# A change to a kernel

A Trainium2 kernel in raw Bass. Each change is traced through the code before it is run; then its result is given, and at the end why.

## The inputs

From the reference program:

~~~python
kernel_name = 'mk_recurrent_d1_jaxref_r4_19575c'
_drawn_inputs = setup_inputs
def setup_inputs(seed: int=0):
    np.random.seed(seed)
    _w = jnp.asarray
    def _L0_attn_setup():
        import jax, jax.numpy as jnp
        import numpy as np
        def soft_clamp(x, lo, hi, sharpness):
            c = (hi + lo) / 2.0
            r = (hi - lo) / 2.0
            xn = (x - c) / (r + 1e-08)
            return jnp.tanh(xn * sharpness) / sharpness * r + c
        key = jax.random.key(seed)
        ks = jax.random.split(key, 7)
        B, L, D, N = (2, 512, 256, 16)
        x = jax.random.normal(ks[0], (B, L, D), dtype=jnp.float32)
        Wdt = jax.random.normal(ks[1], (D, D), dtype=jnp.float32) * 0.02
        bdt = jnp.full((D,), -2.0, dtype=jnp.float32)
        WB = jax.random.normal(ks[2], (N, D), dtype=jnp.float32) * (1.0 / np.sqrt(D))
        WC = jax.random.normal(ks[3], (N, D), dtype=jnp.float32) * (1.0 / np.sqrt(D))
        A_log = jax.random.normal(ks[4], (D, N), dtype=jnp.float32) * 0.1
        Dp = jnp.full((D,), 0.1, dtype=jnp.float32)
        return {'x': x, 'Wdt': Wdt, 'bdt': bdt, 'WB': WB, 'WC': WC, 'A_log': A_log, 'Dp': Dp}
    _L0_attn_in = _L0_attn_setup()
    def _L0_ffn_setup():
        import jax, jax.numpy as jnp
        import numpy as np
        import math
        N_EXP = 8
        TOP_K = 2
        CAPACITY_FACTOR = 1.25
        def _capacity(num_tokens):
            cap = math.floor(TOP_K * CAPACITY_FACTOR * num_tokens / N_EXP)
            cap += cap % 2
            return int(cap)
        key = jax.random.key(seed)
        k1, k2, k3, k4 = jax.random.split(key, 4)
        B, C, d = (4, 256, 256)
        x = jax.random.normal(k1, (B, C, d), dtype=jnp.float32)
        w_g = jax.random.normal(k2, (d, N_EXP), dtype=jnp.float32) * 0.02
        c_fc = jax.random.normal(k3, (N_EXP, d, 4 * d), dtype=jnp.float32) * 0.02
        c_proj = jax.random.normal(k4, (N_EXP, 4 * d, d), dtype=jnp.float32) * 0.02
        return {'x': x, 'w_g': w_g, 'c_fc': c_fc, 'c_proj': c_proj}
    _L0_ffn_in = _L0_ffn_setup()
    _d = {'L0_attn_x': _L0_attn_in['x'], 'L0_attn_Wdt': _L0_attn_in['Wdt'], 'L0_attn_bdt': _L0_attn_in['bdt'], 'L0_attn_WB': _L0_attn_in['WB'], 'L0_attn_WC': _L0_attn_in['WC'], 'L0_attn_A_log': _L0_attn_in['A_log'], 'L0_attn_Dp': _L0_attn_in['Dp'], 'L0_ffn_w_g': _L0_ffn_in['w_g'], 'L0_ffn_c_fc': _L0_ffn_in['c_fc'], 'L0_ffn_c_proj': _L0_ffn_in['c_proj']}
    _x0 = _d['L0_attn_x']
    _d['L0_attn_x'] = jax.random.normal(jax.random.fold_in(jax.random.key(seed), 1), (4, 1024, 256), dtype=_x0.dtype)
    del _x0
    return _d
def setup_inputs(seed=0):
    import zlib
    import numpy as np
    out = dict(_drawn_inputs(seed))
    spreads = {'L0_attn_bdt': (-2.0, 0.6), 'L0_attn_Dp': (0.10000000149011612, 0.6)}
    factors = {'L0_attn_Wdt': 8.0, 'L0_attn_A_log': 8.0}
    for name, (base, spread) in spreads.items():
        noise = np.random.default_rng([zlib.crc32(name.encode()), seed]).standard_normal(out[name].shape)
        drawn = base * np.exp(spread * noise) if base else spread * noise
        out[name] = jnp.asarray(drawn.astype(out[name].dtype))
    for name, factor in factors.items():
        out[name] = (out[name] * factor).astype(out[name].dtype)
    return out
~~~

## The kernel

This version passes the check below. Parts that the changes do not touch are left out, as marked.

~~~python
import math
from contextlib import ExitStack
import concourse.bass as bass
from concourse import mybir
NB, NT, D, NS = 4, 1024, 256, 16
NE, CAP, FF = 8, 1280, 1024
P = 128
DH = D // P
TOK = NB * NT
TILES = TOK // P
CH = NT // P
HALF = 64
NHALF = NT // HALF
BLK = 16
NBLK = NT // BLK
BPB = P // BLK
QUAD = 4
QPB = BLK // QUAD
RING = 2 * BLK
SLOTS = NE * CAP
TS = 256
TPE = CAP // TS
SC = SLOTS // P
EC = CAP // P
YPAD = 2 * BLK
FC = FF // P
CLAMP = 20.0
DT_LO, DT_HI, SHARP = 0.001, 0.1, 0.5
DT_C, DT_R = (DT_HI + DT_LO) / 2, (DT_HI - DT_LO) / 2
DT_K = DT_R / SHARP
Z_TOP = 2.0
HALVES = NT // HALF
WIN = 2 * QUAD - 1
NG = NB * DH
PREP_BANKS = (4, 5)
CONSTS, CONSTS_A = 15, 12
PIECES = 16
CRING = 4 * HALF
def build(nc, x, wdtT, bdt, wb, wc, a_log, dpar, w_g, c_fc, c_proj, out):
    f32, bf16, i32 = mybir.dt.float32, mybir.dt.bfloat16, mybir.dt.int32
    ALU, ACT, AX = mybir.AluOpType, mybir.ActivationFunctionType, mybir.AxisListType
    ctx = ExitStack()
    span = lambda first, count: slice(first, first + count)
    with ctx:
        def sb(name, shape, dt=f32):
            return ctx.enter_context(nc.sbuf_tensor(name, shape, dt))
        def sem(name):
            return ctx.enter_context(nc.semaphore(name))
        xnd = nc.dram_tensor("xnd", (TOK, D), f32, kind="Internal").ap()
        xg = nc.dram_tensor("xg", (SLOTS + P, D), f32, kind="Internal").ap()
        yg = nc.dram_tensor("yg", (SLOTS + P, D), f32, kind="Internal").ap()
        xts = nc.dram_tensor("xts", (CH, P, DH, NB, P), f32, kind="Internal").ap()
        ys = nc.dram_tensor("ys", (NT + YPAD, NB, D), f32, kind="Internal").ap()
# ... lines 54 to 61 left out
        a16 = sb("a16", [P, DH * NS])
        be = sb("be", [P, NT, 2])
        ccol = sb("ccol", [P, CRING, DH])
        mv = sb("mv", [P, TILES, 2])
# ... lines 66 to 68 left out
        ARENA = 40816
        arena = sb("arena", [P, ARENA])
        at = [0]
        def take(n):
            at[0] += n
            assert at[0] <= ARENA, at[0]
            return arena[:, at[0] - n:at[0]]
        SD = NB * DH * HALF
        tanhb = take(2 * P * HALF).rearrange("p (f s t) -> p f s t", f=2, t=HALF)
        stage = take(2 * 2 * SD).rearrange("p (f w s) -> p f w s", f=2, w=2)
        da = take(RING * P).rearrange("p (t d) -> p t d", d=P)
# ... lines 80 to 106 left out
        prep_space = arena[:, prep_at:prep_at + NB * D]
        assert at[0] - prep_at >= NB * D
        dsb = take(DH)
        gflat = take(4 * NB * D)
# ... lines 111 to 113 left out
        dnat = gflat[:, 3 * NB * D:4 * NB * D].rearrange("p (f s) -> p f s", f=2)
        xnat = tanhb[:, 1].rearrange("p s t -> p (s t)").rearrange("p (b i d) -> p b i d", b=NB, i=CH)
        xnT = arena[:, 18432:26624].rearrange("p (i k b t) -> p i k b t", i=CH, k=DH, b=NB)
        at2 = [hr_at + RING * P + BLK * NG * WIN]
        def lay(n):
            at2[0] += n
            assert at2[0] <= hr_at + RING * P + BLK * NG * WIN + DH * TS + FC * TS + 2 * D, at2[0]
            return arena[:, at2[0] - n:at2[0]]
        wg_sb = lay(DH * 32).rearrange("p (k m) -> p k m", k=DH)
# ... lines 123 to 125 left out
        JT = TILES
# ... lines 127 to 131 left out
        ohf = wp.rearrange("p k d -> p (k d)")[:, 0:512].rearrange("p (e k j) -> p e k j", e=NE, k=2)
        tot = wp.rearrange("p k d -> p (k d)")[:, 512:1024].rearrange("p (e k j) -> p e k j", e=NE, k=2)
        inc = wp.rearrange("p k d -> p (k d)")[:, 1024:1536].rearrange("p (e k j) -> p e k j", e=NE, k=2)
        keepm = wp.rearrange("p k d -> p (k d)")[:, 1536:2048].rearrange("p (e k j) -> p e k j", e=NE, k=2)
        lows = lay(P)
        top = lay(2 * JT).rearrange("p (k j) -> p k j", k=2)
        eix = lay(2 * JT).rearrange("p (k j) -> p k j", k=2)
        rank = lay(2 * JT).rearrange("p (k j) -> p k j", k=2)
        keep = lay(2 * JT).rearrange("p (k j) -> p k j", k=2)
        rowid_i = lay(2 * JT).bitcast(i32).rearrange("p (k j) -> p k j", k=2)
        rowid = lay(2 * JT).rearrange("p (k j) -> p k j", k=2)
        nowhere = lay(1)
        pw = lay(4 * JT).rearrange("p (k j) -> p k j", k=4)
        alog = lay(DH * NS)
        rows_of = lambda a: a.rearrange("p (j d) -> p j d", d=D)
        homes = [(0, rows_of(wf.rearrange("p k f -> p (k f)"))), (8, rows_of(wp.rearrange("p k d -> p (k d)"))),
                 (16, rows_of(hid.rearrange("p k s -> p (k s)"))), (24, rows_of(xt.rearrange("p k s -> p (k s)"))),
                 (26, yrow), (28, xrow[:, :, :]), (30, rows_of(wf.rearrange("p k f -> p (k f)"))[:, 0:2])]
        home_of = lambda j: max(n for n, (first, _) in enumerate(homes) if first <= j)
        by_chunk = "p (i b d) -> p i b d"
        flat = lambda a: a.rearrange("p k d -> p (k d)")
        xl = tanhb[:, 0].rearrange("p s t -> p (s t)").rearrange(by_chunk, i=CH, b=NB)
        yl = tanhb[:, 1].rearrange("p s t -> p (s t)").rearrange(by_chunk, i=CH, b=NB)
        pair_in = [flat(wf).rearrange(by_chunk, i=2, b=NB), flat(wp).rearrange(by_chunk, i=2, b=NB), gtail[:, 0:2]]
        on_hid = flat(hid).rearrange(by_chunk, i=2, b=NB)
        on_stage = stage[:, 0].rearrange("p w s -> p (w s)").rearrange("p (b d) -> p b d", b=NB)
        gate = [gtail[:, 2], prep_space.rearrange("p (b d) -> p b d", b=NB), on_hid[:, 0], on_hid[:, 1], on_stage] + [pair_in[i % 3][:, 0] for i in range(5, CH)]
        diag = [xt.rearrange("p k s -> p (k s)").rearrange("p (w m) -> p w m", w=4),
                yrow.rearrange("p c d -> p (c d)").rearrange("p (w m) -> p w m", w=4)]
        ps = [ctx.enter_context(nc.psum_tensor(f"ps{i}", [P, 512], f32)) for i in range(8)]
        ld_x = [sem(f"ld_x{k}") for k in range(CH)]
        ld_w = sem("ld_w")
        ld_v = sem("ld_v")
        memz = sem("memz")
        padz = sem("padz")
        moe_zero = sem("moe_zero")
        consts = sem("consts")
        picks = sem("picks")
        ld_a = sem("ld_a")
        rest_done = sem("rest_done")
        stat_chain = sem("stat_chain")
        stat_ready = sem("stat_ready")
        rstd_ready = sem("rstd_ready")
        xn_ready = sem("xn_ready")
        xt_ps = sem("xt_ps")
        xt_sb = sem("xt_sb")
        z_ps = sem("z_ps")
        z_used = sem("z_used")
        act_chain = sem("act_chain")
# ... lines 181 to 218 left out
        ac_ready = sem("ac_ready")
        ta_ps = sem("ta_ps")
        da_done = sem("da_done")
        tu_ps = sem("tu_ps")
# ... lines 223 to 231 left out
        decay_ready = sem("decay_ready")
        y_out = sem("y_out")
        xrow_in = sem("xrow_in")
        xt_tp = sem("xt_tp")
# ... lines 236 to 243 left out
        g_in = [sem(f"g_in{k}") for k in range(3)]
        x_in = [sem(f"x_in{k}") for k in range(CH)]
        y_in = [sem(f"y_in{k}") for k in range(CH)]
        dg_ready = sem("dg_ready")
        comb_ps = sem("comb_ps")
        silu_done = sem("silu_done")
        f_mul = sem("f_mul")
        o_ready = sem("o_ready")
        o_out = sem("o_out")
        xn_tok = x.rearrange("b (i p) d -> p b i d", p=P)
        ys_tok = ys[YPAD:].rearrange("(i p) b d -> p i b d", p=P)
        out_tok = out.rearrange("b (i p) d -> p b i d", p=P)
        work = []
        for m in range(NE):
            work += [("turn", m * TPE, 0, 1)]
            for i in range(m * TPE, (m + 1) * TPE):
                work += [("up", i, j, 4) for j in range(FC // 2)]
                work += [("turn", i + 1, 0, 1)] if (i + 1) % TPE else []
                work += [("down", i, c, 8) for c in range(2)]
        QUADS, MOE_AT, MOE_QUADS, COMBINE_AT, LAST_HALF = NT // QUAD, 41, 230, 237, 240
# ... lines 264 to 266 left out
        for w in work:
            by_quad[MOE_AT + (n + w[3] // 2) * (MOE_QUADS - MOE_AT) // total].append(w)
            n += w[3]
        assert not any(by_quad[MOE_QUADS:])
        SEND_AT, FETCH_AT = 16, 930
        at_step = {SEND_AT + 2 * n: ("send", n) for n in range(2 * TILES)}
        at_step.update({FETCH_AT + n: ("fetch", n) for n in range(2 * TILES)})
        moved = [[] for _ in range(NBLK)]
        for qd, items in enumerate(by_quad):
            moved[qd // QPB] += [(kind, i) for kind, i, j, _ in items if kind == "turn" or (kind == "down" and j == 1)]
        first_up = {next(q for q, items in enumerate(by_quad) if ("up", m * TPE, 0, 4) in items) // QPB: m for m in range(NE)}
        assert len(first_up) == NE
        def source(h):
            if h < 2:
                return xnT[:, 0, :, :, h * HALF:(h + 1) * HALF]
            return xch[:, h // 2 % 2, :, :, h % 2 * HALF:(h % 2 + 1) * HALF]
        delayed = sorted(k + 1 for k in at_step)
        input_at, norm_at = {}, {}
        for h in range(2, HALVES):
            for table, pieces, lo_, hi_ in ((input_at, PIECES, (4 * h - 6) * BLK + 13, (4 * h - 4) * BLK), (norm_at, 2, (4 * h - 2) * BLK, (4 * h - 1) * BLK)):
                free_ = [k for k in delayed if k not in at_step and lo_ <= k < hi_ and k not in input_at and k not in norm_at]
                spare = [k for k in range(lo_, hi_) if k not in free_ and k not in input_at and k not in norm_at]
                chosen = sorted((free_ + spare)[:pieces])
                assert len(chosen) == pieces, (h, lo_, hi_)
                for c, k in enumerate(chosen):
                    table[k] = (h, c)
        block = ctx.enter_context(nc.Block())
        @block.sync
        def _(sp):
            for i in range(CH):
                sp.dma_start(xnat[:, :, i, :], xn_tok[:, :, i, :]).then_inc(ld_x[i], 16)
                if i == 0:
                    sp.dma_start(wdt_sb, wdtT.rearrange("(k p) m -> p k m", p=P)).then_inc(ld_w, 16)
            sp.wait_ge(memz, 1)
            sp.dma_start(yg[SLOTS:SLOTS + P, :], zeros[:, 0:D]).then_inc(padz, 16)
            def clear(i):
                sp.dma_start(xg[i * NT:(i + 1) * NT, :].rearrange("(r p) d -> p r d", p=P),
                             zeros[:, 0:D].unsqueeze(1).broadcast_to([P, CH, D])).then_inc(moe_zero, 16)
            clear(0)
            clear(1)
            for i in range(CH):
                sp.wait_ge(xn_ready, i + 1)
                sp.dma_start(xnd.rearrange("(b i p) d -> p b i d", p=P, i=CH)[:, :, i, :], xnat[:, :, i, :]).then_inc(xn_out, 16)
                if i >= 1:
                    sp.wait_ge(xt_sb, i + 1)
                    sp.dma_start(xts[i], xnT[:, i]).then_inc(xT_out, 16)
            def load_chunk(i):
                sp.dma_start(xch[:, i % 2], xts[i]).then_inc(xch_in[i % 2], 16)
            sp.wait_ge(xT_out, 16 * (CH - 1))
            load_chunk(1)
            def load_rows(n):
                first, home = homes[n]
                count = home.shape[1]
                sp.dma_start(home, xnd[first * P:(first + count) * P, :].rearrange("(j p) d -> p j d", p=P)).then_inc(tile_in[n], 16)
            sp.wait_ge(padz, 16)
            sp.sem_inc(y_out, 1)
            for i in range(2, SLOTS // NT):
                clear(i)
            sp.wait_ge(xn_out, 16 * CH)
# ... lines 326 to 329 left out
            def store_y(n, at):
                sp.wait_ge(y_sb, n + 1)
                sp.dma_start(ys[at, :, :].rearrange("t b (k d) -> (t b k) d", k=DH), ysb).then_inc(y_out, 16)
            def move_rows(kind, i):
                if kind == "turn" and i == 0:
                    sp.wait_ge(sent, 16 * 2 * TILES)
                    sp.dma_start(xrow[:, :, :], xg[0:TS, :].rearrange("(c p) d -> p c d", p=P)).then_inc(xrow_in, 16)
                if kind == "turn" and i + 1 < NE * TPE:
                    sp.wait_ge(xt_tp, i + 1)
                    sp.dma_start(xrow[:, :, :], xg[(i + 1) * TS:(i + 2) * TS, :].rearrange("(c p) d -> p c d", p=P)).then_inc(xrow_in, 16)
                if kind == "down":
                    sp.wait_ge(ye_sb, i + 2)
                    sp.dma_start(yg[i * TS:(i + 1) * TS, :].rearrange("(c p) d -> p c d", p=P), yrow).then_inc(ye_out, 16)
            for blk in range(NBLK):
                if blk in first_up:
                    m = first_up[blk]
                    if m == 0:
                        sp.wait_ge(sent, 16 * 2 * TILES)
                    sp.wait_ge(mm1_ps, m * (TPE * FC // 2) + 1)
                    sp.dma_start(wf, c_fc[m].rearrange("(k p) f -> p k f", p=P)).then_inc(wf_in, 16)
                    sp.wait_ge(mm2_ps, m * (TPE * 2) + 1)
                    sp.dma_start(wp, c_proj[m].rearrange("(k p) d -> p k d", p=P)).then_inc(wp_in, 16)
                if blk % 8 == 2 and blk // 8 + 2 < CH:
                    i = blk // 8 + 2
                    if i >= 3:
                        sp.wait_ge(du_ready, PIECES * 2 * (i - 1))
                    if i >= 2:
                        sp.wait_ge(bc_ps, 2 * (i - 1))
                        sp.wait_ge(dn_ready, 2 * (i - 1))
                    load_chunk(i)
                store_y(blk, span(blk * BLK, BLK))
                if blk == 3:
                    sp.wait_ge(sent, 16 * 4)
                    load_rows(6)
                for kind, i in moved[blk]:
                    move_rows(kind, i)
                if blk == NBLK - 2:
                    sp.wait_ge(ta_ps, LAST_HALF + 1)
                    for i in range(CH):
                        sp.dma_start(xl[:, i], xn_tok[:, :, i, :]).then_inc(x_in[i], 16)
            sp.wait_ge(ta_ps, NT // QUAD + 1)
            for i in range(CH - 1):
                sp.wait_ge(y_out, 16 * (i * BPB + BPB + 2) + 1)
                sp.dma_start(yl[:, i], ys_tok[:, i]).then_inc(y_in[i], 16)
            store_y(NBLK, slice(NBLK * BLK, (NBLK + 1) * BLK))
            store_y(NBLK + 1, slice((NBLK + 1) * BLK, (NBLK + 2) * BLK))
            sp.wait_ge(y_out, 16 * (NBLK + 2) + 1)
            sp.dma_start(yl[:, CH - 1], ys_tok[:, CH - 1]).then_inc(y_in[CH - 1], 16)
            for i in range(CH):
                sp.wait_ge(o_ready, i + 1)
                sp.dma_start(out_tok[:, :, i, :], xl[:, i]).then_inc(o_out, 16)
            sp.wait_ge(o_out, 16 * CH)
            sp.wait_ge(xn_out, 16 * CH)
        @block.gpsimd
        def _(pool):
            g = nc.gpsimd
            n = [0]
            def made(ins):
                n[0] += 1
                ins.then_inc(consts, 1)
            g.memset(wc_sb, 0.0).then_inc(wc_zero, 1)
            g.memset(wg_sb, 0.0).then_inc(wg_zero, 1)
            g.memset(zeros[:, :], 0.0).then_inc(memz, 1)
            made(g.memset(ident[:, :], 0.0))
            made(g.memset(ones[:, :], 1.0))
            g.memset(pick[:, :, :], 0.0).then_inc(picks, 1)
            made(g.memset(bsum[:, :], 0.5))
            made(g.memset(neghalf[:, :], -0.5))
            made(g.memset(dtbias[:, :], -DT_C * SHARP / (DT_R + 1e-8)))
            made(g.memset(lows, 1.0))
            made(g.memset(keepm, 1.0))
            made(g.memset(ccol[:, CRING - BLK:CRING, :], 0.0))
# ... lines 402 to 405 left out
            made(g.affine_select(out=ident[:, :], in_=ident[:, :], compare_op=ALU.not_equal, fill=1.0, base=0,
                                 pattern=[[-1, P]], channel_multiplier=1))
            assert n[0] == CONSTS_A, n[0]
            q4 = bsum[:, :].rearrange("p (b c) -> p b c", b=NB)
            rs = rstd[:, :].rearrange("p (b i) -> p b i", b=NB)
            for i in range(CH):
                pool.wait_ge(stat_ready, i + 1)
                g.tensor_tensor(rs[:, :, i], vare[:, i, :], neghalf[:, :], ALU.pow).then_inc(rstd_ready, 1)
                if i == 1:
# ... lines 415 to 419 left out
                    made(g.affine_select(out=q4, in_=q4, compare_op=ALU.is_ge, fill=0.0, base=31,
                                         pattern=[[32, NB], [0, 32]], channel_multiplier=-1))
                    assert n[0] == CONSTS, n[0]
                if 2 <= i < 6:
                    pk = pick[:, span((i - 2) * QUAD, QUAD), :].rearrange("p t (g n) -> p t g n", g=NG)
                    if i == 2:
                        pool.wait_ge(picks, 1)
                    g.affine_select(out=pk, in_=pk, compare_op=ALU.not_equal, fill=1.0, base=-NG * QUAD * (i - 2),
                                    pattern=[[-NG, QUAD], [-1, NG], [0, NS]], channel_multiplier=1).then_inc(picks, 1)
            def send(n):
                j, k = divmod(n, 2)
                first, home = homes[home_of(j)]
                g.indirect_dma_start(out=xg, out_offset=bass.IndirectOffsetOnAxis(ap=slot_of[:, k, j:j + 1], axis=0),
                                     in_=home[:, j - first, :], in_offset=None).then_inc(sent, 16)
            def fetch(n):
                i, k, b = n // 8, n // 4 % 2, n % 4
                g.indirect_dma_start(out=pair_in[i % 3][:, k, b, :], out_offset=None, in_=yg,
                                     in_offset=bass.IndirectOffsetOnAxis(ap=slot_of[:, k, b * CH + i:b * CH + i + 1], axis=0))\
                    .then_inc(g_in[i % 3], 16)
# ... lines 439 to 441 left out
            def scale_of(slot, count):
                pool.wait_ge(m_ready, count)
                g.tensor_tensor(sv[:, slot, 1:2], mx, neghalf[:, 0:1], ALU.pow).then_inc(s_ready, 1)
            def scaled_c(half, ccols, count, blk):
                pool.wait_ge(s_ready, count)
                pool.wait_ge(win_ready, max(1, blk - 1))
                g.tensor_tensor(cs[:, blk % 2], ccols, sv[:, half * BLK:(half + 1) * BLK, 1:2].broadcast_to([P, BLK, DH]), ALU.mult)\
                    .then_inc(cs_ready, 1)
            for step in range(NT):
                kind, n = at_step.get(step, ("", 0))
                scale_of((step - 1) % RING, step + 1 + BLK)
                if step % BLK == 0:
                    scaled_c(1 - step // BLK % 2, ccol[:, span((step - BLK) % CRING, BLK), :], step + 1 + BLK, step // BLK + 1)
                if kind == "send":
                    if n == 0:
                        pool.wait_ge(moe_zero, 16 * (SLOTS // NT))
                    else:
                        pool.wait_ge(sent, 16 * n)
                    pool.wait_ge(tile_in[home_of(n // 2)], 16)
                elif kind == "fetch":
                    if n == 0:
                        pool.wait_ge(padz, 16)
# ... lines 464 to 466 left out
                    if n % 8 == 0 and n // 8 >= 3:
                        pool.wait_ge(comb_ps, 2 * (n // 8 - 2))
                if kind == "send":
                    send(n)
                elif kind == "fetch":
                    fetch(n)
            scale_of(RING - 1, NT + 1 + BLK)
            scaled_c(1, ccol[:, span((NT - BLK) % CRING, BLK), :], NT + 1 + BLK, NBLK + 1)
        @block.vector
        def _(dve):
            v = nc.vector
            links = [0]
            def link(ins):
                links[0] += 1
                ins.then_inc(stat_chain, 1)
                dve.wait_ge(stat_chain, links[0])
            mvt = mv[:, :, :].rearrange("p (b i) s -> p b i s", b=NB)
            def statistics(i):
                dve.wait_ge(ld_x[i], 16)
                for b in range(NB):
                    last = v.bn_stats(out=stats[:, i % 2, b, :], in_=xnat[:, b, i, :])
                link(last)
                for b in range(NB):
                    last = v.bn_aggr(out=mvt[:, b, i, :], in_=stats[:, i % 2, b, :])
                link(last)
                v.tensor_scalar(vare[:, i, :], mvt[:, :, i, 1], 1e-5, None, ALU.add).then_inc(stat_ready, 1)
            def normalize(i):
                dve.wait_ge(rstd_ready, i + 1)
                for b in range(NB):
                    j = b * CH + i
                    last = v.tensor_scalar(xnat[:, b, i, :], xnat[:, b, i, :], mv[:, j, 0:1], rstd[:, j:j + 1],
                                           ALU.subtract, ALU.mult)
                last.then_inc(xn_ready, 1)
            def input_piece(h, c):
                k, b, t0 = c // 8, c // 2 % 4, c % 2 * (HALF // 2)
                if c == 0:
                    dve.wait_ge(th_ready, h + 1)
                    dve.wait_ge(x_ps, 4 * h - 4)
                v.tensor_tensor(stage[:, h % 2, 1, :].rearrange("p (t b k) -> p k b t", b=NB, k=DH)[:, k, b, span(t0, HALF // 2)],
                                stage[:, h % 2, 0, :].rearrange("p (k b t) -> p k b t", b=NB, k=DH)[:, k, b, span(t0, HALF // 2)],
                                source(h)[:, k, b, span(t0, HALF // 2)], ALU.mult).then_inc(du_ready, 1)
            def scan_input(h, c):
                k, pair = c // 2, slice(c % 2 * 2, c % 2 * 2 + 2)
                dve.wait_ge(th_ready, h + 1)
                v.tensor_tensor(stage[:, h % 2, 1, :].rearrange("p (t b k) -> p k b t", b=NB, k=DH)[:, k, pair, :],
                                stage[:, h % 2, 0, :].rearrange("p (k b t) -> p k b t", b=NB, k=DH)[:, k, pair, :],
                                source(h)[:, k, pair, :], ALU.mult).then_inc(du_ready, PIECES // 4)
            def norm_of_input(h, c):
                part = span(c * (HALF // 2), HALF // 2)
                if c == 0:
                    dve.wait_ge(sums_ready, h + 1)
                v.scalar_tensor_tensor(be[:, span(h * HALF + c * (HALF // 2), HALF // 2), 0], sqsum[:, h % 2, 0, part], 1.0 / CLAMP ** 2,
                                       sqsum[:, h % 2, 1, part], ALU.mult, ALU.mult).then_inc(norm_ready, 1)
            for s_, c_ in ((T_ready, BLK), (v_ready, BLK), (ac_ready, BLK), (m_ready, BLK), (h_ready, BLK), (q_ready, BLK)):
                dve.sem_inc(s_, c_)
# ... lines 522 to 525 left out
            dve.wait_ge(a_exp, 1)
            v.tensor_scalar(a16[:, :], alog, -DT_K / 16.0, None, ALU.mult).then_inc(a_ready, 1)
            for i in range(1, CH):
                if i + 1 < CH:
# ... lines 530 to 536 left out
            def hop(ins):
                hops[0] += 1
                ins.then_inc(rt_chain, 1)
                dve.wait_ge(rt_chain, hops[0])
            hop(v.tensor_copy(iom, iom_i))
            hop(v.tensor_copy(rowid, rowid_i))
            hop(v.tensor_scalar(nowhere, rowid[:, 0, 0:1], float(2 * TOK + SLOTS), None, ALU.add))
            dve.wait_ge(lg_ps, 1)
            hop(v.tensor_copy(lg.rearrange("p e (b i) -> p e b i", b=NB), ps[6][:, 0:NE * JT].rearrange("p (i b e) -> p e b i", b=NB, e=NE)))
            for k in range(2):
                cur = lg if k == 0 else lgw
                hop(v.tensor_reduce(out=top[:, k, :], in_=cur.rearrange("p e j -> p j e"), axis=AX.X, op=ALU.max))
                hop(v.tensor_tensor(tmp, cur, top[:, k, :].unsqueeze(1).broadcast_to([P, NE, JT]), ALU.is_equal))
                hop(v.tensor_tensor(tmp, tmp, iom, ALU.mult))
                hop(v.tensor_reduce(out=eix[:, k, :], in_=tmp.rearrange("p e j -> p j e"), axis=AX.X, op=ALU.min))
                v.tensor_tensor(ohf[:, :, k, :], iom, eix[:, k, :].unsqueeze(1).broadcast_to([P, NE, JT]), ALU.is_equal).then_inc(rt_in, 1)
                if k == 0:
                    dve.wait_ge(rt_in, 1)
                    hop(v.scalar_tensor_tensor(lgw, ohf[:, :, 0, :], -3e38, lg, ALU.mult, ALU.add))
            v.tensor_tensor(pw[:, 0, :], top[:, 1, :], top[:, 0, :], ALU.subtract).then_inc(gap_ready, 1)
            for h in range(2):
                for c in range(2):
                    norm_of_input(h, c)
            dve.wait_ge(rank_ps, 1)
            kj = "p e k j -> p (e k j)"
            hop(v.tensor_copy(tot, ps[6][:, :].rearrange("p (e k j) -> p e k j", e=NE, k=2)))
            hop(v.tensor_tensor_scan(inc.rearrange(kj), keepm.rearrange(kj), tot.rearrange(kj), 0.0, ALU.mult, ALU.add))
            hop(v.tensor_tensor(inc, inc, tot, ALU.subtract))
            hop(v.tensor_tensor(inc, inc, ps[7][:, :].rearrange("p (e k j) -> p e k j", e=NE, k=2), ALU.add))
            hop(v.tensor_tensor(inc, inc, ohf, ALU.mult))
            hop(v.tensor_reduce(out=rank, in_=inc.rearrange("p e k j -> p k j e"), axis=AX.X, op=ALU.add))
            hop(v.tensor_scalar(keep, rank, float(CAP), None, ALU.is_lt))
            hop(v.tensor_scalar(eix, eix, float(NE), float(CAP), ALU.add, ALU.mult))
            hop(v.tensor_tensor(rank, rank, eix, ALU.add))
            hop(v.scalar_tensor_tensor(rank, rank, nowhere, keep, ALU.subtract, ALU.mult))
            hop(v.tensor_scalar(rank, rank, nowhere, None, ALU.add))
            v.tensor_copy(slot_of[:, :, :], rank).then_inc(rt_out, 1)
            dve.wait_ge(gap_exp, 1)
            hop(v.tensor_scalar(pw[:, 1, :], pw[:, 3, :], 1.0, None, ALU.add))
            hop(v.reciprocal(pw[:, 2, :], pw[:, 1, :]))
            hop(v.tensor_tensor(pw[:, 3, :], pw[:, 3, :], pw[:, 2, :], ALU.mult))
            v.tensor_tensor(wsel[:, :, :], pw[:, 2:4, :], keep, ALU.mult).then_inc(route_ready, 1)
            def maximum(now):
                dve.wait_ge(q_ready, now)
                v.tensor_scalar(mx, qv, 1.0, None, ALU.max).then_inc(m_ready, 1)
            def product(slot, before, now):
                dve.wait_ge(h_ready, now)
                v.tensor_tensor(vv, hr[:, before, :], da[:, slot, :], ALU.mult).then_inc(v_ready, 1)
            def update(slot, before, now):
                dve.wait_ge(s_ready, now)
                v.scalar_tensor_tensor(hr[:, slot, :], vv, sv[:, before, 1:2], ur[:, slot, :], ALU.mult, ALU.add).then_inc(h_ready, 1)
            def following(slot, before, now):
                dve.wait_ge(T_ready, now)
                v.tensor_tensor_scan(horner, sv[:, before, 1:2].broadcast_to([P, 2]), terms[:, slot, 1:3], terms[:, slot, 0:1],
                                     ALU.mult, ALU.add).then_inc(q_ready, 1)
            sending = {k for k, (kind, _) in at_step.items() if kind == "send"}
            dve.wait_ge(s_ready, BLK)
            dve.wait_ge(u_done, 2)
            for m in range(CH):
                for k in range(P):
                    slot, before = k % RING, (k - 1) % RING
                    now = m * P + (k + 1 + BLK)
                    step = m * P + k
                    if step in sending:
                        maximum(now)
                    product(slot, before, now)
                    if step - 1 in sending:
                        following(slot - 1, (slot - 2) % RING, now - 1)
                    if step not in sending and step - 1 not in sending:
                        maximum(now)
                    dve.wait_ge(v_ready, now)
                    v.tensor_tensor_reduce(out=junk[:, 0, :], in0=vv, in1=ur[:, slot, :], scale=2.0 / CLAMP ** 2, scalar=0.0,
                                           op0=ALU.mult, op1=ALU.add, accum_out=ac[:, 1:2])
                    if step - 1 in sending:
                        maximum(now)
                    if k % QUAD == QUAD - 1:
                        dve.wait_ge(u_done, m * (P // QUAD) + (k // QUAD + 3))
                    elif k % BLK == 0:
                        dve.wait_ge(y_done, m * BPB + (k // BLK + 2))
                    v.tensor_tensor_reduce(out=junk[:, 1, :], in0=vv, in1=vv, scale=1.0 / CLAMP ** 2, scalar=0.0,
                                           op0=ALU.mult, op1=ALU.add, accum_out=ac[:, 0:1]).then_inc(ac_ready, 1)
                    if step in sending:
                        update(slot, before, now)
                    if step in input_at:
                        input_piece(*input_at[step])
                    elif step in norm_at:
                        norm_of_input(*norm_at[step])
                    dve.wait_ge(ac_ready, now)
                    v.tensor_reduce(out=terms[:, slot, 0:2], in_=ac.unsqueeze(2).broadcast_to([P, 2, 32]), axis=AX.X, op=ALU.add,
                                    apply_transpose=True).then_inc(T_ready, 1)
                    if step in sending:
                        continue
                    if step - 1 in sending or step + 1 in sending:
                        dve.wait_ge(s_ready, now)
                        following(slot, before, now)
                        update(slot, before, now)
                    else:
                        update(slot, before, now)
                        following(slot, before, now)
            dve.wait_ge(q_ready, NT + 1 + BLK)
            v.tensor_scalar(mx, qv, 1.0, None, ALU.max).then_inc(m_ready, 1)
            def gated(i):
                dve.wait_ge(y_in[i], 16)
                dve.wait_ge(silu_done, 2 * (i + 1))
                v.tensor_tensor(yl[:, i], yl[:, i], gate[i], ALU.mult).then_inc(f_mul, 1)
            def onto_input(i):
                dve.wait_ge(x_in[i], 16)
                dve.wait_ge(f_mul, i + 1)
                v.tensor_tensor(xl[:, i], xl[:, i], yl[:, i], ALU.add).then_inc(o_ready, 1)
            gated(0)
            for i in range(CH - 1):
                if i + 1 < CH - 1:
                    gated(i + 1)
                onto_input(i)
            gated(CH - 1)
            onto_input(CH - 1)
        @block.scalar
        def _(act):
            a = nc.scalar
            links = [1]
            def link(ins):
                links[0] += 1
                ins.then_inc(act_chain, 1)
                act.wait_ge(act_chain, links[0])
            act.dma_start(alog.rearrange("p (k n) -> p k n", k=DH), a_log.rearrange("(k p) n -> p k n", p=P)).then_inc(ld_a, 16)
            act.dma_start(bdt_sb, bdt.rearrange("(k p) -> p k", p=P), allow_slow_non_contiguous=True).then_inc(ld_v, 16)
            act.dma_start(dsb, dpar.rearrange("(k p) -> p k", p=P), allow_slow_non_contiguous=True).then_inc(ld_v, 16)
            act.dma_start(wb_sb, wb.rearrange("(k p) m -> p k m", p=P)).then_inc(ld_w, 16)
            act.wait_ge(wc_zero, 1)
            for v_ in range(2):
                act.dma_start(wc_sb[:, v_, :, v_ * NS:(v_ + 1) * NS], wc.rearrange("(k p) m -> p k m", p=P)[:, :, v_ * NS:(v_ + 1) * NS])\
                    .then_inc(ld_w, 16)
            act.wait_ge(wg_zero, 1)
            act.dma_start(wg_sb[:, :, 0:NE], w_g.rearrange("(k p) m -> p k m", p=P)).then_inc(ld_w, 16)
            act.wait_ge(memz, 1)
            def clear_states(t):
                return a.activation(hr[:, span(t, BLK), :], zeros[:, 0:P].unsqueeze(1).broadcast_to([P, BLK, P]), ACT.Copy)
# ... lines 674 to 679 left out
            def turned(i):
                act.wait_ge(xt_ps, i + 1)
                for k in range(DH):
                    last = a.activation(xnT[:, i, k].rearrange("p b t -> p (b t)"), ps[k][:, :], ACT.Copy)
                last.then_inc(xt_sb, 1)
            def logits_out(i):
                act.wait_ge(lgt_ps, i + 1)
                a.activation(lgt[:, i % 2], ps[2 + i % 2][:, 0:P], ACT.Copy).then_inc(lgt_sb, 1)
            def rates_out(h, bank):
                act.wait_ge(z_ps, h + 1)
                flat = stage[:, h % 2, 0, :]
                for k in range(DH):
                    last = a.activation(flat[:, k * HALF * NB:(k + 1) * HALF * NB], ps[bank][:, k * HALF * NB:(k + 1) * HALF * NB],
                                        ACT.Relu, bias=bdt_sb[:, k:k + 1], scale=-1.0)
                last.then_inc(z_used, 1)
            def logs_of(h):
                flat = stage[:, h % 2, 0, :]
                act.wait_ge(z_used, h + 1)
                link(a.activation(flat, flat, ACT.Exp, scale=-1.0))
                a.activation(flat, flat, ACT.Ln, bias=1.0, scale=math.exp(Z_TOP)).then_inc(sp_half, 1)
            def soft_clamp(h):
                act.wait_ge(sp_half, h + 1)
                a.activation(stage[:, h % 2, 0, :], stage[:, h % 2, 0, :], ACT.Tanh, bias=dtbias[:, :],
                             scale=SHARP / (DT_R + 1e-8)).then_inc(th_raw, 1)
                act.wait_ge(th_raw, h + 1)
                a.activation(stage[:, h % 2, 0, :], stage[:, h % 2, 0, :], ACT.Copy, bias=DT_C / DT_K).then_inc(th_ready, 1)
            def b_and_c_out(h, bank):
                act.wait_ge(bc_ps, h + 1)
                if h >= 2:
                    act.wait_ge(e_ps, h - 1)
                cols = slice(h * HALF, (h + 1) * HALF)
                a.activation(be[:, cols, 1], ps[bank][:, 0:HALF], ACT.Copy, scale=DT_K)
                a.activation(sqb[:, h % 2], ps[bank][:, 0:HALF], ACT.Square, scale=DT_K)
                a.activation(ccol[:, span(h * HALF % CRING, HALF), :].rearrange("p t k -> p k t"),
                             ps[bank][:, HALF:3 * HALF].rearrange("p (k t) -> p k t", k=DH), ACT.Copy).then_inc(bc_used, 1)
            def skip_of(h):
                for k in range(DH):
                    last = a.activation(dnat[:, h % 2].rearrange("p (t b k) -> p k b t", b=NB, k=DH)[:, k], source(h)[:, k],
                                        ACT.Copy, scale=dsb[:, k:k + 1])
                last.then_inc(dn_ready, 1)
            def squares_of(h):
                act.wait_ge(du_ready, PIECES * (h + 1))
                if h == 1:
                    act.wait_ge(e_ps, 1)
                a.activation(sqh, stage[:, h % 2, 1, :].rearrange("p (t b k) -> p k b t", b=NB, k=DH), ACT.Square).then_inc(sq_ready, 1)
            def sums_out(h, bank):
                act.wait_ge(e_ps, h + 1)
                if h >= 2:
                    act.wait_ge(norm_ready, 2 * (h - 1))
                a.activation(sqsum[:, h % 2].rearrange("p w t -> p (w t)"), ps[bank][:, 3 * HALF:5 * HALF], ACT.Copy).then_inc(sums_ready, 1)
            def tanh_ops(f, first, count):
                src = stage[:, f, 0, :].rearrange("p (k b t) -> p b k t", b=NB, k=DH)
                dst = tanhb[:, f, :, :].rearrange("p (b k n) t -> p b k n t", b=NB, k=DH)
                for c in range(first, first + count):
                    k, n_ = divmod(c, NS)
                    last = a.activation(dst[:, :, k, n_, :], src[:, :, k, :], ACT.Tanh, scale=a16[:, c:c + 1])
                return last
            def tanh_part(first, count, t0, t1):
                src = stage[:, 0, 0, :].rearrange("p (k b t) -> p b k t", b=NB, k=DH)
                dst = tanhb[:, 0, :, :].rearrange("p (b k n) t -> p b k n t", b=NB, k=DH)
                for c in range(first, first + count):
                    k, n_ = divmod(c, NS)
                    last = a.activation(dst[:, :, k, n_, t0:t1], src[:, :, k, t0:t1], ACT.Tanh, scale=a16[:, c:c + 1])
                return last
            def decay_op(f, c):
                part = tanhb[:, f, :, c * BLK:(c + 1) * BLK]
                a.activation(part, part, ACT.Exp, scale=16.0).then_inc(decay_ready, 1)
            turned(0)
            act.wait_ge(ld_v, 32)
# ... lines 749 to 800 left out
            def inputs_out_of_psum(n):
                act.wait_ge(x_ps, n + 1)
                a.activation(xin, ps[3][:, P:2 * P], ACT.Copy).then_inc(x_sb, 1)
            inputs_out_of_psum(0)
            def windows(n):
                act.wait_ge(cs_ready, n)
                act.wait_ge(y_done, n + 1)
                for b in range(NB):
                    last = a.activation(win[32 * b:32 * b + 32, :, QUAD - 1, DH * b:DH * (b + 1)], cs[32 * b:32 * b + 32, n % 2], ACT.Copy)
                last.then_inc(win_ready, 1)
            def y_out_of_psum(n):
                act.wait_ge(y_done, n + 2)
                act.wait_ge(y_out, n * 16 + 1)
                a.activation(ysb, ps[3][:, 0:P], ACT.Copy).then_inc(y_sb, 1)
            def weights_of(n):
                if n >= 2:
                    act.wait_ge(comb_ps, n - 1)
                for w in range(4):
                    col = (n % 2 * 2 + w // 2) * CH + n // 2
                    last = a.activation(diag[n % 2][:, w, :], ident[:, :], ACT.Copy, scale=wsel[:, w % 2, col:col + 1])
                last.then_inc(dg_ready, 1)
            def gate_of(n):
                if n == 2:
                    act.wait_ge(norm_ready, 2 * HALVES)
                act.wait_ge(comb_ps, n + 1)
                a.activation(gate[n // 2][:, n % 2 * 2:n % 2 * 2 + 2, :].rearrange("p b d -> p (b d)"), ps[4 + n % 2][:, :],
                             ACT.Silu).then_inc(silu_done, 1)
            for blk in range(NBLK):
                half, f = blk % 2, blk // 4 % 2
# ... lines 830 to 834 left out
                for q in range(QPB):
# ... lines 836 to 839 left out
                    if q == 1:
                        y_out_of_psum(blk)
                    act.wait_ge(ta_ps, quad + 2)
                    a.activation(da[:, t:t + QUAD, :].rearrange("p t d -> p (t d)"), ps[q % 2][:, :], ACT.Copy)\
                        .then_inc(da_done, 1)
# ... lines 845 to 893 left out
                    elif blk + 4 < NBLK and quad % 16 < 15:
                        if (blk % 4 == 0 and q == 0) or quad == 3:
                            act.wait_ge(th_ready, blk // 4 + 2)
                            act.wait_ge(ta_ps, blk // 4 * (HALF // QUAD) + 1)
                            if blk == 0:
                                act.wait_ge(xn_out, 16 * CH)
# ... lines 900 to 927 left out
        def _(pe):
            t = nc.tensor
            pe.wait_ge(consts, CONSTS_A)
            def turn(i):
                pe.wait_ge(xn_ready, i + 1)
                if i >= 1:
                    pe.wait_ge(xt_sb, i)
                for k in range(DH):
                    for b in range(NB):
                        last = t.transpose(ps[k][:, b * P:(b + 1) * P], xnat[:, b, i, k * P:(k + 1) * P], ident[:, :])
                last.then_inc(xt_ps, 1)
            def logits(i):
                if i >= 2:
                    pe.wait_ge(lgt_sb, i - 1)
                for b in range(NB):
                    for k in range(DH):
                        last = t.matmul(ps[2 + i % 2][32 * b:32 * b + 32, 0:P], wg_sb[:, k, :], xnT[:, i, k, b, :],
                                        start=k == 0, stop=k == DH - 1)
                last.then_inc(lgt_ps, 1)
            def logits_turned(i):
                pe.wait_ge(lgt_sb, i + 1)
                return t.matmul(ps[6][:, i * NB * NE:(i + 1) * NB * NE], lgt[:, i % 2],
                                ident[:, :].rearrange("p (b e) -> p b e", b=NB)[:, :, 0:NE], start=True, stop=True)
            def time_rates(h, bank):
                for w in range(DH):
                    for k in range(DH):
                        last = t.matmul(ps[bank][:, w * NB * HALF:(w + 1) * NB * HALF], wdt_sb[:, k, w * P:(w + 1) * P], source(h)[:, k],
                                        start=k == 0, stop=k == DH - 1)
                last.then_inc(z_ps, 1)
            def b_and_c(h, bank):
                pe.wait_ge(z_used, h + 1)
                for w, sbw in enumerate((wb_sb, wc_sb[:, 0], wc_sb[:, 1])):
                    for b in range(NB):
                        for k in range(DH):
                            last = t.matmul(ps[bank][32 * b:32 * b + 32, w * HALF:(w + 1) * HALF], sbw[:, k, :], source(h)[:, k, b, :],
                                            start=k == 0, stop=k == DH - 1)
                last.then_inc(bc_ps, 1)
            def sums_of_squares(h, bank):
                pe.wait_ge(bc_used, h + 1)
                pe.wait_ge(sq_ready, h + 1)
                for b in range(NB):
                    for k in range(DH):
                        t.matmul(ps[bank][32 * b:32 * b + 32, 3 * HALF:4 * HALF], ones[:, 0:32], sqh[:, k, b, :],
                                 start=k == 0, stop=k == DH - 1)
                t.matmul(ps[bank][:, 4 * HALF:5 * HALF], bsum[:, :], sqb[:, h % 2], start=True, stop=True).then_inc(e_ps, 1)
# ... lines 973 to 1001 left out
            def turn_rows():
                for k in range(DH):
                    for c in range(2):
                        last = t.transpose(ps[6][:, k * TS + c * P:k * TS + (c + 1) * P], xrow[:, c, k * P:(k + 1) * P], ident[:, :])
                return last
            def turn_inputs(f, block_):
                c = block_ * P
                return t.transpose(ps[3][:, P:2 * P], stage[:, f, 1, c:c + P], ident[:, :])
            pe.wait_ge(picks, 1 + BLK // QUAD)
            turn_inputs(0, 0).then_inc(x_ps, 1)
            waiting = [rt_out, 1]
            def after_evictions():
                pe.wait_ge(*waiting)
# ... lines 1015 to 1030 left out
            def combine(n):
# ... lines 1032 to 1034 left out
                if n >= 2:
                    pe.wait_ge(silu_done, n - 1)
                pe.wait_ge(dg_ready, n + 1)
                pe.wait_ge(g_in[i % 3], 16 * 8 * (i // 3 + 1))
                for b in range(2):
                    for k in range(2):
                        last = t.matmul(ps[4 + n % 2][:, b * D:(b + 1) * D], diag[n % 2][:, 2 * b + k, :],
                                        pair_in[i % 3][:, k, n % 2 * 2 + b, :], start=k == 0, stop=k == 1)
                last.then_inc(comb_ps, 1)
            turns = 0
            for blk in range(NBLK):
                f = blk // 4 % 2
                pe.wait_ge(decay_ready, blk + 1)
                for q in range(QPB):
# ... lines 1049 to 1052 left out
                    for j in range(QUAD):
                        s = (blk % 4) * BLK + q * QUAD + j
                        last = t.transpose(ps[q % 2][:, j * P:(j + 1) * P], tanhb[:, f, :, s], ident[:, :])
                    last.then_inc(ta_ps, 1)
                    pe.wait_ge(u_done, quad + 1)
                    if q == 0:
# ... lines 1059 to 1118 left out
def kernel(**inputs):
# ... lines 1120 to 1123 left out
    def state_columns(w):
        wt = _np.transpose(w)
        return _np.ascontiguousarray(_np.concatenate([wt] * DH, axis=1))
# ... lines 1127 to 1140 left out
    for name, a in laid.items():
        a = _np.ascontiguousarray(a)
        arrays[f"in_{name}"] = a
        args.append(nc.dram_tensor(f"in_{name}", a.shape, _mybir.dt.from_np(a.dtype), kind="ExternalInput").ap())
    out = nc.dram_tensor("out_0", (NB, NT, D), _mybir.dt.float32, kind="ExternalOutput").ap()
# ... lines 1146 to 1149 left out
~~~

## The check

Each version is built for the chip and then run in the instruction-level simulator with its race detector on. The run must end, and the outputs must be finite and agree with the reference within bounds. A version can fail by a data race, a semaphore race, a deadlock, NaN or inf, wrong values, a read of memory that it has not written, or a refusal by the build. The simulator fills memory that was never written with NaN and refuses most reads of bytes that still belong to an earlier tile.

## Change 1, to the kernel above

~~~diff
--- before.py
+++ after.py
@@ -150,12 +150,12 @@
         home_of = lambda j: max(n for n, (first, _) in enumerate(homes) if first <= j)
         by_chunk = "p (i b d) -> p i b d"
         flat = lambda a: a.rearrange("p k d -> p (k d)")
-        xl = tanhb[:, 0].rearrange("p s t -> p (s t)").rearrange(by_chunk, i=CH, b=NB)
-        yl = tanhb[:, 1].rearrange("p s t -> p (s t)").rearrange(by_chunk, i=CH, b=NB)
+        yl = tanhb[:, 0].rearrange("p s t -> p (s t)").rearrange(by_chunk, i=CH, b=NB)
         pair_in = [flat(wf).rearrange(by_chunk, i=2, b=NB), flat(wp).rearrange(by_chunk, i=2, b=NB), gtail[:, 0:2]]
         on_hid = flat(hid).rearrange(by_chunk, i=2, b=NB)
         on_stage = stage[:, 0].rearrange("p w s -> p (w s)").rearrange("p (b d) -> p b d", b=NB)
         gate = [gtail[:, 2], prep_space.rearrange("p (b d) -> p b d", b=NB), on_hid[:, 0], on_hid[:, 1], on_stage] + [pair_in[i % 3][:, 0] for i in range(5, CH)]
+        xl = gate[0:CH - 1] + [pair_in[2][:, 1]]
         diag = [xt.rearrange("p k s -> p (k s)").rearrange("p (w m) -> p w m", w=4),
                 yrow.rearrange("p c d -> p (c d)").rearrange("p (w m) -> p w m", w=4)]
         ps = [ctx.enter_context(nc.psum_tensor(f"ps{i}", [P, 512], f32)) for i in range(8)]
@@ -290,6 +290,9 @@
                 assert len(chosen) == pieces, (h, lo_, hi_)
                 for c, k in enumerate(chosen):
                     table[k] = (h, c)
+        GATED_AT = 964
+        gated_at = {GATED_AT + n: divmod(n, 8) for n in range(8 * (CH - 1))}
+        assert not gated_at.keys() & (input_at.keys() | norm_at.keys())
         block = ctx.enter_context(nc.Block())
         @block.sync
         def _(sp):
@@ -365,19 +368,27 @@
                     move_rows(kind, i)
                 if blk == NBLK - 2:
                     sp.wait_ge(ta_ps, LAST_HALF + 1)
-                    for i in range(CH):
-                        sp.dma_start(xl[:, i], xn_tok[:, :, i, :]).then_inc(x_in[i], 16)
-            sp.wait_ge(ta_ps, NT // QUAD + 1)
-            for i in range(CH - 1):
-                sp.wait_ge(y_out, 16 * (i * BPB + BPB + 2) + 1)
-                sp.dma_start(yl[:, i], ys_tok[:, i]).then_inc(y_in[i], 16)
+                    for i in range(CH - 1):
+                        sp.wait_ge(y_out, 16 * (i * BPB + BPB + 2) + 1)
+                        sp.dma_start(yl[:, i], ys_tok[:, i]).then_inc(y_in[i], 16)
+            def load_x(i):
+                if i < CH - 1:
+                    sp.wait_ge(f_mul, 8 * (i + 1))
+                else:
+                    sp.wait_ge(comb_ps, 2 * 6)
+                sp.dma_start(xl[i], xn_tok[:, :, i, :]).then_inc(x_in[i], 16)
+            load_x(CH - 1)
+            for i in range(5):
+                load_x(i)
             store_y(NBLK, slice(NBLK * BLK, (NBLK + 1) * BLK))
+            for i in range(5, CH - 1):
+                load_x(i)
             store_y(NBLK + 1, slice((NBLK + 1) * BLK, (NBLK + 2) * BLK))
             sp.wait_ge(y_out, 16 * (NBLK + 2) + 1)
             sp.dma_start(yl[:, CH - 1], ys_tok[:, CH - 1]).then_inc(y_in[CH - 1], 16)
             for i in range(CH):
                 sp.wait_ge(o_ready, i + 1)
-                sp.dma_start(out_tok[:, :, i, :], xl[:, i]).then_inc(o_out, 16)
+                sp.dma_start(out_tok[:, :, i, :], yl[:, i]).then_inc(o_out, 16)
             sp.wait_ge(o_out, 16 * CH)
             sp.wait_ge(xn_out, 16 * CH)
         @block.gpsimd
@@ -576,6 +587,12 @@
             hop(v.reciprocal(pw[:, 2, :], pw[:, 1, :]))
             hop(v.tensor_tensor(pw[:, 3, :], pw[:, 3, :], pw[:, 2, :], ALU.mult))
             v.tensor_tensor(wsel[:, :, :], pw[:, 2:4, :], keep, ALU.mult).then_inc(route_ready, 1)
+            def gated_piece(i, c):
+                if c == 0:
+                    dve.wait_ge(y_in[i], 16)
+                    dve.wait_ge(silu_done, 2 * (i + 1))
+                part = yl[:, i].rearrange("p b d -> p (b d)")[:, c * P:(c + 1) * P]
+                v.tensor_tensor(part, part, gate[i].rearrange("p b d -> p (b d)")[:, c * P:(c + 1) * P], ALU.mult).then_inc(f_mul, 1)
             def maximum(now):
                 dve.wait_ge(q_ready, now)
                 v.tensor_scalar(mx, qv, 1.0, None, ALU.max).then_inc(m_ready, 1)
@@ -621,6 +638,8 @@
                         input_piece(*input_at[step])
                     elif step in norm_at:
                         norm_of_input(*norm_at[step])
+                    elif step in gated_at:
+                        gated_piece(*gated_at[step])
                     dve.wait_ge(ac_ready, now)
                     v.tensor_reduce(out=terms[:, slot, 0:2], in_=ac.unsqueeze(2).broadcast_to([P, 2, 32]), axis=AX.X, op=ALU.add,
                                     apply_transpose=True).then_inc(T_ready, 1)
@@ -635,20 +654,15 @@
                         following(slot, before, now)
             dve.wait_ge(q_ready, NT + 1 + BLK)
             v.tensor_scalar(mx, qv, 1.0, None, ALU.max).then_inc(m_ready, 1)
-            def gated(i):
-                dve.wait_ge(y_in[i], 16)
-                dve.wait_ge(silu_done, 2 * (i + 1))
-                v.tensor_tensor(yl[:, i], yl[:, i], gate[i], ALU.mult).then_inc(f_mul, 1)
             def onto_input(i):
                 dve.wait_ge(x_in[i], 16)
-                dve.wait_ge(f_mul, i + 1)
-                v.tensor_tensor(xl[:, i], xl[:, i], yl[:, i], ALU.add).then_inc(o_ready, 1)
-            gated(0)
+                dve.wait_ge(f_mul, 8 * (i + 1))
+                v.tensor_tensor(yl[:, i], yl[:, i], xl[i], ALU.add).then_inc(o_ready, 1)
             for i in range(CH - 1):
-                if i + 1 < CH - 1:
-                    gated(i + 1)
                 onto_input(i)
-            gated(CH - 1)
+            dve.wait_ge(y_in[CH - 1], 16)
+            dve.wait_ge(silu_done, 2 * CH)
+            v.tensor_tensor(yl[:, CH - 1], yl[:, CH - 1], gate[CH - 1], ALU.mult).then_inc(f_mul, 8)
             onto_input(CH - 1)
         @block.scalar
         def _(act):
~~~

### Trace

1. Hunks in order.
- Layout: `xl` leaves tanhb[:,0]; `yl` moves from tanhb[:,1] to tanhb[:,0]; `xl` becomes gate[0..6] plus `pair_in[2][:, 1]`.
- Tables: `GATED_AT = 964`, `gated_at` maps steps 964 to 1019 to (i, c), with an assert against the other tables.
- Sync: at `blk == NBLK - 2` the y loads replace the x loads; `load_x` waits on f_mul or comb_ps; output leaves from `yl`.
- Vector: `gated_piece` multiplies 128 columns, f_mul +1 each; it is called inside the step loop; the tail gate of chunk 7 gives f_mul +8; `onto_input` writes `yl`.

2. Sizes. tanhb[:,0] holds 128*64 = 8192 floats; `yl` needs 8*4*256 = 8192. Each gate buffer holds 4*256 = 1024 floats, and 8 pieces of 128 cover it. The views `xl[i]` are [P, NB, D], as `xn_tok[:, :, i, :]` is. These are SBUF operands for the Vector engine, so the shapes close.

3. Is tanhb[:,0] free when y lands? Blocks 60 to 63 have f = 15 % 2 = 1 and blocks 56 to 59 have f = 0. The retained `sp.wait_ge(ta_ps, LAST_HALF + 1)` waits for 241. ACT uses `ta_ps, quad + 2` for quad's transposes, so 241 covers quad 239, the last of block 59. The transposes reading half 0 are complete. No later half uses f = 0.

4. Are the y rows in DRAM by then? Chunk i reads ys rows from 32 + 128i, written by stores 8i+2 to 8i+9. The waits are 161 for i=0, 545 for i=3, 929 for i=6, which are 10, 34 and 58 stores plus the initial 1. ACT refills ysb only after `act.wait_ge(y_out, n * 16 + 1)`, so stores do not overlap and the count names completed ones. At blk 62, 63 stores have been issued, so 929 is attainable.

5. f_mul values. Pieces of chunk 0 bring it to 8, chunk 3 to 32, chunk 6 to 56, chunk 7 to 64. `load_x(i)` waits 8*(i+1) before overwriting gate[i], whose last reader is the eighth piece. `onto_input(i)` waits the same value. The counts agree.

6. `load_x(7)` writes `pair_in[2][:, 1]`. Chunks 2 and 5 use pair_in[2]; comb_ps 12 is after n = 10 and 11, which is chunk 5. Gate 5 occupies only index 0 there, and chunk 7 uses pair_in[1]. The write is ordered after the last matmul reader.

7. Can the y wait be met at step 964? The first added Vector wait is
`dve.wait_ge(y_in[i], 16)` with i = 0, c = 0, step = 964, that is block 60, fifth step. The only increment of y_in[0] is the DMA under `if blk == NBLK - 2`, which is blk 62. In that iteration, ahead of it, stands `store_y(62, ...)` with `sp.wait_ge(y_sb, 63)`. So the question is how far the scan must be for y_sb to reach 63.

8. y_sb 63 comes from `y_out_of_psum(62)`, which begins `act.wait_ge(y_done, 64)`. The placement of outputs says what this stands for: store n goes to ys rows 16n, and `ys_tok` starts at row YPAD = 32, so store 62 holds times 960 to 975. Stores 0 and 1 are padding, and store 65 holds block 63.

9. A cross-check from the Vector side. At the first step of block b it waits y_done b+2: at step 960, m=7 and k=64, so 56 + 4 + 2 = 62. That wait protects the hr ring of 32 slots, where block 60 overwrites block 58. So y_done 62 means block 58 read out, and y_done 64 means block 60 read out.

10. A second cross-check from the C side. `windows(n)` waits cs_ready n and y_done n+1, so window n leads to y_done n+2. For n = 62 it needs cs_ready 62. Pool gives arguments 1, 2, ..., 65: argument 62 falls at Pool step 976, since `step // BLK + 1` = 62, with C columns 960 to 975. It waits `s_ready` 976 + 1 + 16 = 993. s_ready 993 needs m_ready 993, issued by the Vector `maximum` whose now is step + 17, hence step 976. The lines that increment y_done are left out, but steps 8, 9 and 10 agree from printed lines.

11. Can anything let Vector pass 964? Its queue is in order, and the wait stands in the middle of step 964. By then product, maximum and the two tensor_tensor_reduce operations of 964 have been issued. Its T_ready, following the piece, is not issued, so m_ready stays at 981. Pool can finish `scaled_c` of step 960 (argument 61, s_ready 977), giving window 61 and y_done 63. ACT may do `y_out_of_psum(61)` and sync may issue store 61. Then sync holds at y_sb 63, ACT at y_done 64 and Pool at m_ready 982. Step 976 is twelve steps beyond the held one.

12. Could silu_done hold first? `gated_piece(0, 0)` also needs silu_done 2. Fetches of chunk 0 are steps 930 to 937 and combining begins at quad 237, step 948. That wait comes after the y_in wait in program order, so it does not alter the cycle. The inner lines of combine are partly left out and are not needed.

13. The remaining table check: `assert not gated_at.keys() & ...`. For h = 15, norm steps are below 59*16 = 944 and input steps below 56*16 = 896. The assert holds, so the build goes past it. The last send is at step 78, so the gated steps take the plain branch.

14. Weighing: the buffer moves, load_x orders and f_mul counts close. One fault remains and is met on every schedule: Vector at step 964 waits for a load that sync issues only after a store whose data depend on the scan through step 975 and the scale at step 976. The cycle is Vector, sync, ACT/PE/Pool, Vector. It is expected to stop as a deadlock before any output is written.

Verdict before the run: it deadlocks (chance of passing: 5 in 100).

### Result

The version deadlocked.

~~~text
DeadlockException: Deadlock detected!
simulate(): machine quiescent with 53 timeline(s) still parked — deadlock:
  core 0 I-16774: parked on SemWait { wait: SyncWait { sync_type: semaphore, id: 207, ant_name: Some("y_in0"), wait_mode: sem_ge_imm, wait_value: Some(16), wait_reg: None }, receive_overhead_ns: 11 }
  core 0 I-21997: parked on SemWait { wait: SyncWait { sync_type: semaphore, id: 172, ant_name: Some("ta_ps"), wait_mode: sem_ge_imm, wait_value: Some(248), wait_reg: None }, receive_overhead_ns: 8 }
[cut]
~~~

## Trying a fix

Steps 7 to 11 found this: `y_in0` at 16 is Vector's wait at step 964. `ta_ps` 248 is likely ACT's `quad + 2` at quad 246, after `y_out_of_psum(61)`. The loads must precede `store_y(62)`; block 60 suits, since Vector waited for `y_done` 62 at step 960.

~~~diff
--- before.py
+++ after.py
@@ -367,5 +367,5 @@
                 for kind, i in moved[blk]:
                     move_rows(kind, i)
-                if blk == NBLK - 2:
+                if blk == NBLK - 4:
                     sp.wait_ge(ta_ps, LAST_HALF + 1)
                     for i in range(CH - 1):
~~~

Store 60 needs `y_done` 62, already met when Vector reaches step 964. The `ta_ps` 241 wait still protects `tanhb[:, 0]`, and 58 completed stores satisfy `y_out` 929 for chunk 6. Each store is ordered after the stores before it, so the later increments are safe. The remaining risk is the left-out placement of `gate_of`, whose `silu_done` must reach 14 before step 1012, and buffer sharing that the deadlock hid. Chance of passing: 85 in 100.

The patched version passed the check.

The pass confirms that the y loads reach Vector from block 60; the patched version was not run on a chip. It cures the fault and gives up no printed overlap. Block 61 (`NBLK - 3`) would likely do too. As far as the printed waits show, "The loads must precede `store_y(62)`" is too wide: chunks 0 and 1, gated from steps 964 and 972, need it, while chunk 2 starts at 980, past step 976. The reading of `ta_ps` and the `gate_of` risk rest on left-out lines.

## Why change 1 failed

The deciding rule is in the code: each queue is in order, so a wait inside the step loop cannot rest on an increment that needs a later step of that loop. Before the change Vector waited for y only after its step loop. A chip would hang too. The Trainium skill's page on debugging hangs names an unsatisfiable set of semaphore waits as a usual cause.

The trace in hindsight. The forecast was right. Step 7 found the wait and its only increment; steps 8 to 11 closed the cycle.

Step 11 is likely false in "ACT at y_done 64". Of the printed waits only ACT's `quad + 2` with quad 246 (block 61, q 2) gives the `ta_ps` value in the message. If that is the parked wait, ACT had not reached block 62.

Step 13 is false in "The last send is at step 78". It is at 16 + 2 * 63 = 142, and the gated steps still take the plain branch.

The meaning of y_done in steps 8 to 10 was inferred, because its increments are left out. The parked y wait settles the doubt of step 12: silu_done did not hold first. The patched version's pass shows that silu_done arrives in time for every gated piece.

To carry over. When work from the tail is moved into a step loop on one engine, take each step that waits and check that the other queue's increment, with every store and wait issued ahead of it, does not need a later step of the same loop.
